# A change to a kernel

A Trainium2 kernel in raw Bass. Each change is traced through the code before it is run; then its result is given, and at the end why.

## The kernel

This version passes the check below. Parts that the changes do not touch are left out, as marked.

~~~python
from contextlib import ExitStack
import concourse.bass as bass
from concourse import mybir
ALU = mybir.AluOpType
ACT = mybir.ActivationFunctionType
AX = mybir.AxisListType
F32 = mybir.dt.float32
F16 = mybir.dt.float16
I32 = mybir.dt.int32
P = 128
RSQRT_LINKS = 12
MAGIC = 1597463007.0
def build(nc, x, ctx_t, wq, bq, wk, bk, wv, bv, wo, bo, gate_t, w_all, out):
    B, N, C = x.shape
    CK, BK = ctx_t.shape
    KV = BK // B
    E = w_all.shape[0] // 3 - 1
    HD = 16
    D = C // HD
    HF = C // P
    HH = HD // HF
    F = w_all.shape[2] // HF
    FC = F // P
    T = B * N
    NT = T // P
    GT = 4
    GC = GT * P
    NG = NT // GT
    UT = 2
    UC = UT * P
    NU = NT // UT
    UB = NU // B
    JP = 4
    CLIP = 10000.0 * D ** 0.5
    SCALE = D ** -0.5
    EPS = 1e-5
# ... lines 37 to 43 stand in the diff
        def sb(name, shape, dt):
            return ctx.enter_context(nc.sbuf_tensor(name, shape, dt))
        def sem(name):
            return ctx.enter_context(nc.semaphore(name))
        bank = [ctx.enter_context(nc.psum_tensor(f"bank{i}", [P, 512], F32)) for i in range(8)]
        x_sb = sb("x_sb", [P, NT, C], F32)
        qx = sb("qx", [P, 2, HF, T], F16)
# ... lines 51 to 55 left out
        logits = sb("logits", [P, NT, E], F32)
# ... lines 57 to 69 left out
        yd = arena[:, 0:4 * 2 * GT * C].bitcast(F32).rearrange("p (r k t c) -> p r k t c", r=2, k=TOP, t=GT)
        rows_d = nc.dram_tensor("rows_d", (T, 2 * C), F16, kind="Internal").ap()
# ... lines 72 to 78 stand in the diff
            n = 1
            for s in shape:
                n *= s
            cols = n * (2 if dt in (F32, I32) else 1)
            a = arena[0:parts, used[0]:used[0] + cols]
            used[0] += (cols + 15) // 16 * 16
            assert used[0] <= E * 3 * 2 * 1024
            if dt != F16:
                a = a.bitcast(dt)
            if len(shape) == 1:
                return a
# ... lines 90 to 95 stand in the diff
        ctx2_b = carve([B, 2, KV], F32, CK - P)
        wk_a = carve([C], F32)
        wk_b = carve([C], F32, CK - P)
        wv_a = carve([C], F32)
# ... lines 100 to 105 stand in the diff
        bk_c = carve([HF], F32)
        bv_r = carve([C], F32, 1)
        bo_r = carve([C], F32, 1)
        ones_r = carve([P], F32, 1)
        ones_f = carve([P], F32)
        bo_bc = carve([C], F32)
        k_f = carve([HF, BK], F32)
        k_h = carve([HF, BK], F16)
# ... lines 114 to 122 stand in the diff
        var_eps = carve([2, GT], F32)
        rstd = carve([2, GT], F32)
        bits = carve([2, GT], I32)
        newton = carve([2, GT], F32)
        q_sum = carve([NG * HF + HF], F32)
        flag = carve([4], F32)
# ... lines 129 to 135 stand in the diff
        xn_l = carve([2, GT, C], F16)
        xn_t = carve([2, 2, HF, GC], F16)
        q_f = carve([2, HF, GC], F32)
        v_f = carve([B, C], F32)
# ... lines 140 to 156 stand in the diff
        rk = sb("rk", [P, NT], F32)
        w1 = sb("w1", [P, NT], F32)
        w2 = sb("w2", [P, NT], F32)
# ... lines 160 to 178 left out
        const_ready = sem("const_ready")
# ... lines 180 to 185 left out
        k_copied = sem("k_copied")
# ... lines 187 to 193 left out
        ln2_link = sem("ln2_link")
# ... lines 195 to 203 left out
        bo_added = sem("bo_added")
        smax_ready = sem("smax_ready")
        smax_used = sem("smax_used")
        mcl_ready = sem("mcl_ready")
        mt_ready = sem("mt_ready")
        mt_copied = sem("mt_copied")
        flag_ready = sem("flag_ready")
        scale_ready = sem("scale_ready")
        st_scored = sem("st_scored")
        st_clipped = sem("st_clipped")
        st_ready = sem("st_ready")
        exp_ready = sem("exp_ready")
        ph_ready = sem("ph_ready")
        pl_ready = sem("pl_ready")
        pv_ready = sem("pv_ready")
        norm_link = sem("norm_link")
# ... lines 220 to 234 stand in the diff
        route_exp = sem("route_exp")
        route_in = sem("route_in")
# ... lines 237 to 247 left out
        x2_stored = [sem("x2_stored0"), sem("x2_stored1")]
# ... lines 249 to 265 left out
        yd_loaded = [sem("yd_loaded0"), sem("yd_loaded1")]
# ... lines 267 to 287 stand in the diff
            eng.wait_ge(settled, count)
            eng.wait_ge(sem_, value)
        def run_slots(eng, body):
# ... lines 291 to 295 left out
            for i in range(NS - 8, NS + 2):
                body(i // 8, i % 8)
        def has(i, ahead):
            return not isinstance(i, int) or 0 <= i + ahead < NS
# ... lines 300 to 306 stand in the diff
            link(dve.tensor_scalar(y.bitcast(I32), bit, -1.0, MAGIC, ALU.mult, ALU.add))
            for _ in range(3):
                link(dve.scalar_tensor_tensor(out=t, in0=y, scalar=-0.5, in1=y, op0=ALU.mult, op1=ALU.mult))
                link(dve.tensor_tensor(t, t, ve, ALU.mult))
                link(dve.scalar_tensor_tensor(out=y, in0=t, scalar=1.5, in1=y, op0=ALU.add, op1=ALU.mult))
        @block.sync
        def _(sp):
# ... lines 314 to 337 left out
            sp.wait_ge(const_ready, N_CONST)
            sp.dma_start(map_d.rearrange("(i p) w -> p i w", p=P),
                         pad_row).then_inc(pad_stored, 16)
            def load_w(q):
                if q >= 4:
                    sp.wait_ge(w_lo, q - 3)
                sp.dma_start(w_stage[:, q % 4, :], w_all[q]).then_inc(w_loaded[q % 4], 16)
# ... lines 345 to 359 stand in the diff
            def slot(it, s):
                i = 8 * it + s
                if has(i, 4):
                    m = (s + 4) % 8
                    if old(i, 4):
                        sp.wait_ge(y_out[s % 4], 16 * (2 * it + s // 4))
                    sp.dma_start(map_sb[:, m, :], map_d[bass.ts(i + 4, P), :]).then_inc(map_loaded[m], 16)
# ... lines 367 to 385 left out
            sp.wait_ge(out_stored, 16 * NG)
        @block.gpsimd
        def _(pool):
            pool.memset(ident[:, :], 0.0).then_inc(const_ready, 1)
# ... lines 390 to 396 stand in the diff
            pool.iota(rank[:, :], pattern=[[-1, E]], base=E, channel_multiplier=0,
                      allow_small_or_imprecise_dtypes=True).then_inc(const_ready, 1)
            pool.memset(tri[:, :], 1.0).then_inc(const_ready, 1)
            pool.memset(ones_h[:, :], 1.0).then_inc(const_ready, 1)
            pool.memset(one_et, 1.0).then_inc(const_ready, 1)
            pool.memset(pad_row, 0).then_inc(const_ready, 1)
            pool.iota(tile_step[:, :], pattern=[[P, NT]], base=0, channel_multiplier=0,
                      allow_small_or_imprecise_dtypes=True).then_inc(const_ready, 1)
            pool.iota(slot_no[:, :], pattern=[[1, NS]], base=0, channel_multiplier=0,
                      allow_small_or_imprecise_dtypes=True).then_inc(const_ready, 1)
            for k in range(TOP):
                pool.iota(slot_row[:, :, k, 0], pattern=[[P, NT]], base=0, channel_multiplier=1).then_inc(const_ready, 1)
# ... lines 409 to 415 stand in the diff
            pool.affine_select(out=ident[:, :], in_=ident[:, :], compare_op=ALU.not_equal, fill=1.0, base=0,
# ... lines 417 to 432 stand in the diff
                    n = 2 * b + s
# ... lines 434 to 436 left out
                    pool.tensor_tensor(xn_l[:, s], xn[:, s], xn_h[:, s], ALU.subtract).then_inc(xnl_ready, 1)
                    xg = x_sb[:, bass.ts(n, GT), :]
                    pool.tensor_tensor(xg, xg, bo_bc.unsqueeze(1).to_broadcast([P, GT, C]),
                                       ALU.add).then_inc(bo_added, 1)
                    for hf in range(HF):
                        pool.wait_ge(qh_ready, HF * n + hf + 1)
# ... lines 443 to 469 stand in the diff
                for k in range(TOP):
# ... lines 471 to 473 left out
            for r in range(2):
                pool.wait_ge(x2_stored[r], 16 * (NU // 2))
            pool.wait_ge(w_lo, 3 * (E + 1))
# ... lines 477 to 494 left out
        def _(act):
# ... lines 496 to 505 left out
            def phase1(b):
                loop = not isinstance(b, int)
                for s in range(2):
# ... lines 509 to 520 left out
                    for hf in range(HF):
# ... lines 522 to 524 left out
                        act.activation(q_f[:, s, hf], bank[2 + hf][:, :], ACT.Identity, bias=bq_c[:, hf:hf + 1],
                                       accum_out=q_sum[:, bass.ds(HF * n + hf, 1)]).then_inc(qf_ready, 1)
                        act.wait_ge(qf_ready, HF * n + hf + 1)
# ... lines 528 to 576 stand in the diff
            for q in range(3):
                split_hi(w_sh[:, q, 0, :], q, 1)
            act.wait_ge(route_in, 1)
            act.activation(w2[:, :], w2[:, :], ACT.Exp).then_inc(route_exp, 1)
# ... lines 581 to 586 stand in the diff
                    for hc in range(FC):
# ... lines 588 to 627 left out
        def _(dve):
            links = [0]
            def link(ins):
                links[0] += 1
# ... lines 632 to 638 stand in the diff
            dve.wait_ge(const_ready, N_CONST)
# ... lines 640 to 650 left out
            for h2 in range(2):
# ... lines 652 to 654 left out
                vh = v_hh[r].rearrange("p b (j h d) -> p b j h d", h=2, d=D)[:, :, :, h2, :]
# ... lines 656 to 658 left out
            def row_max(n, s):
                for i in range(GT):
                    for hf in range(HF):
                        dve.wait_ge(smax_ready, HF * (GT * n + i) + hf + 1)
                        dve.tensor_reduce(m_raw[:, s, i, bass.ts(hf, HH)],
                                          bank[4 + hf][:, :].rearrange("p (h k) -> p h k", h=HH),
                                          AX.X, ALU.max).then_inc(smax_used, 1)
# ... lines 666 to 672 stand in the diff
                    n = 2 * b + s
                    seen = [LN1_LINKS * n]
                    def link1(ins, hold=True):
                        seen[0] = seen[0] + 1
                        ins.then_inc(ln1_link, 1)
                        if hold:
                            dve.wait_ge(ln1_link, seen[0])
# ... lines 680 to 697 left out
            row_max(NG - 1, 1)
            dve.wait_ge(flag_ready, 1)
# ... lines 700 to 769 stand in the diff
                ins.then_inc(route_link, 1)
# ... lines 771 to 773 left out
            dve.wait_ge(lg_copied, NU)
# ... lines 775 to 910 left out
        def _(pe):
            def mm(o, a, b, first, last, check=False):
                return pe.matmul(o, a, b, start=first, stop=last, skip_group_check=not check)
# ... lines 914 to 928 left out
            THREE = ((0, 0), (0, 1), (1, 0))
# ... lines 930 to 938 left out
            def max_t(n, s):
                pe.wait_ge(mcl_ready, n + 1)
# ... lines 941 to 947 stand in the diff
                for s in range(2):
# ... lines 949 to 975 left out
            pe.wait_ge(qf_ready, NG * HF)
            mm(bank[7][:, 0:HF * NG + HF], ones_f, q_sum, True, True).then_inc(flag_ready, 1)
            max_t(NG - 1, 1)
            pe.wait_ge(mt_copied, NG)
# ... lines 980 to 1091 stand in the diff
            mm(bank[7][:, E * NT:2 * E * NT], ones_h[:, :], a_et, False, True).then_inc(count_ready, 1)
# ... lines 1093 to 1169 left out
def kernel(**inputs):
# ... lines 1171 to 1175 left out
    def rows(w):
# ... lines 1177 to 1197 left out
~~~

## The check

Each version is built for the chip and then run in the instruction-level simulator with its race detector on. The run must end, and the outputs must be finite and agree with the reference within bounds. A version can fail by a data race, a semaphore race, a deadlock, NaN or inf, wrong values, a read of memory that it has not written, or a refusal by the build. The simulator fills memory that was never written with NaN and refuses most reads of bytes that still belong to an earlier tile.

## Change 1, to the kernel above

~~~diff
--- before.py
+++ after.py
@@ -37,7 +37,8 @@
     TOP = 2
     NS = (TOP * NT + E - 1 + 7) // 8 * 8
     NGB = 6
-    OW = 2 * D + 2
+    RT = 4
+    RP = P // RT
     x_tiles = x.rearrange("b n c -> (b n) c").rearrange("(t p) c -> p t c", p=P)
     out_tiles = out.rearrange("b n c -> (b n) c").rearrange("(t p) c -> p t c", p=P)
     with ExitStack() as ctx:
@@ -72,7 +73,7 @@
         map_d = nc.dram_tensor("map_d", (NS * P, 4), I32, kind="Internal").ap()
         y_d = nc.dram_tensor("y_d", (TOP * T + NS * P, C), F32, kind="Internal").ap()
         ident = sb("ident", [P, P], F16)
-        gate_hl = sb("gate_hl", [P, 2, HF, E], F16)
+        gate_hl = sb("gate_hl", [P, HF, 2, E], F16)
         gate_f = sb("gate_f", [P, HF, E], F32)
         used = [0]
         def carve(shape, dt, parts=P):
@@ -90,6 +91,7 @@
             names = "abcde"[:len(shape)]
             return a.rearrange(f"p ({' '.join(names)}) -> p {' '.join(names)}",
                                **{k: v for k, v in zip(names, shape)})
+        loads_from = used[0]
         ctx_a = carve([BK], F32)
         ctx_b = carve([BK], F32, CK - P)
         ctx2_a = carve([B, 2, KV], F32)
@@ -100,6 +102,7 @@
         wv_b = carve([C], F32, CK - P)
         wq_f = carve([HF, C], F32)
         wo_f = carve([HF, C], F32)
+        loads_to = used[0]
         wq_hl = carve([2, HF, C], F16)
         wo_hl = carve([2, HF, C], F16)
         bq_c = carve([HF], F32)
@@ -114,9 +117,10 @@
         k_l = carve([HF, BK], F16)
         head_mask = carve([HH], F16)
         k_blk = carve([2, B, HF, HH, KV], F16)
-        v_blk_h = carve([B, HD // 2, OW], F16)
+        v_blk_h = carve([B, HD // 2, 2 * D], F16)
         v_blk_l = carve([B, HD // 2, 2 * D], F16)
-        neg_ind = carve([HD // 2, 2, KV], F16)
+        ones_blk = carve([2 * D], F16)
+        neg_ind = carve([HF, 2, KV], F16)
         m_t = carve([T], F16)
         stats = carve([2, GT, 6], F32)
         mean_var = carve([2, GT, 2], F32)
@@ -129,7 +133,7 @@
         exp_scale = carve([1], F32)
         carrier = carve([1], F32)
         m_raw = carve([2, GT, HD], F32)
-        m_cl = carve([2, GT, HD], F16)
+        m_cl = carve([2, GT, RT, RP], F16)
         shared_from = used[0]
         xn = carve([2, GT, C], F32)
         xn_h = carve([2, GT, C], F16)
@@ -140,17 +144,15 @@
         v_hh = carve([B, C], F16)
         used[0] = shared_from
         p_f = carve([4, 512], F32)
-        p_h = carve([4, 512], F16)
-        p_l = carve([4, 512], F16)
-        r_sum = carve([2, UT, HD], F32)
-        o_f = carve([2, UT, C], F32)
-        o_h = carve([2, UT, C], F16)
-        o_l = carve([2, UT, C], F16)
-        o_t = carve([2, UT, 2, HF, P], F16)
+        p_h = carve([2, 4, 512], F16)
+        p_l = carve([2, 4, 512], F16)
+        r_sum = carve([HF, UC], F32)
+        o_f = carve([2, HF, UC], F32)
+        used[0] = loads_from
+        o_hl = carve([2, 2, HF, UC], F16)
         x2 = carve([2, UT, C], F32)
         x2_hl = carve([2, UT, 2, C], F16)
-        x2_h = x2_hl[:, :, :, 0]
-        x2_l = x2_hl[:, :, :, 1]
+        assert used[0] <= loads_to
         rank = sb("rank", [P, E], F32)
         m1 = sb("m1", [P, NT], F32)
         m2 = sb("m2", [P, NT], F32)
@@ -220,15 +222,12 @@
         of_ready = sem("of_ready")
         oh_ready = sem("oh_ready")
         ol_ready = sem("ol_ready")
-        ot_ready = sem("ot_ready")
-        ot_copied = sem("ot_copied")
         y_ready = sem("y_ready")
         y_added = sem("y_added")
         x2_ready = sem("x2_ready")
         x2h_ready = sem("x2h_ready")
         x2l_ready = sem("x2l_ready")
-        x2t_ready = sem("x2t_ready")
-        x2t_copied = sem("x2t_copied")
+        x2t_got = [sem("x2t_got0"), sem("x2t_got1")]
         lg_ready = sem("lg_ready")
         lg_copied = sem("lg_copied")
         route_link = sem("route_link")
@@ -267,21 +266,16 @@
         yd_link = sem("yd_link")
         fin_ready = sem("fin_ready")
         block = ctx.enter_context(nc.Block())
-        LAST_LAG = 5
-        N_CONST = 28
+        LAST_LAG = 6
+        N_CONST = 32
         N_KV = 17
         def batches(eng, body):
             body(0)
             with eng.Fori(1, B) as b:
                 body(b)
-        def run_units(eng, body):
-            for u in range(2 * UB):
-                body(u, u % UB)
-            with eng.Fori(2, B) as b:
-                for s in range(UB):
-                    body(UB * b + s, s)
-            for s in range(LAST_LAG):
-                body(NU + s, s % UB)
+        def run_units(body):
+            for u in range(NU + LAST_LAG):
+                body(u)
         def apart(eng, sem_, value, settled, count):
             if not isinstance(value, int):
                 value = eng.to_reg(value)
@@ -300,7 +294,7 @@
         def old(u, least):
             return not isinstance(u, int) or u >= least
         def known(u, lag):
-            return not isinstance(u, int) or 0 <= u - lag < NU
+            return 0 <= u - lag < NU
         def rsqrt(dve, link, var, ve, bit, t, y):
             link(dve.tensor_scalar(ve, var, EPS, None, ALU.add))
             link(dve.tensor_scalar(bit, ve.bitcast(I32), 1, None, ALU.logical_shift_right))
@@ -345,15 +339,14 @@
             for q in range(3):
                 load_w(q)
             rows_t = rows_d.rearrange("(t p) c -> p t c", p=P)
-            def store_rows(v, s):
+            for v in range(NU):
                 sp.wait_ge(x2l_ready, v + 1)
+                for t in range(UT):
+                    sp.dma_start_transpose(
+                        qx[:, :, :, bass.ts(UT * v + t, P)].rearrange("p s h t -> p (s h) t"),
+                        x2_hl[:, v % 2, t].rearrange("p a c -> p (a c)")).then_inc(x2t_got[v % 2], 16)
                 sp.dma_start(rows_t[:, bass.ts(v, UT), :],
-                             x2_hl[:, s % 2].rearrange("p t a c -> p t (a c)")).then_inc(x2_stored[s % 2], 16)
-            for s in range(UB):
-                store_rows(s, s)
-            with sp.Fori(1, B) as b:
-                for s in range(UB):
-                    store_rows(UB * b + s, s)
+                             x2_hl[:, v % 2].rearrange("p t a c -> p t (a c)")).then_inc(x2_stored[v % 2], 16)
             for q in range(3, 3 * (E + 1)):
                 load_w(q)
             sp.wait_ge(map_stored, 16 * TOP * NT)
@@ -390,7 +383,8 @@
             pool.memset(head_mask, 1.0).then_inc(const_ready, 1)
             pool.memset(neg_ind, 0.0).then_inc(const_ready, 1)
             pool.memset(ones_r, 1.0).then_inc(const_ready, 1)
-            pool.memset(m_t.bitcast(F32), 0.0).then_inc(const_ready, 1)
+            pool.memset(m_cl, 0.0).then_inc(const_ready, 1)
+            pool.memset(ones_blk, 0.0).then_inc(const_ready, 1)
             pool.memset(ones_f, 1.0).then_inc(const_ready, 1)
             pool.memset(v_blk_h, 0.0).then_inc(const_ready, 1)
             pool.memset(v_blk_l, 0.0).then_inc(const_ready, 1)
@@ -409,7 +403,7 @@
                 pool.iota(slot_row[:, :, k, 1], pattern=[[P, NT]], base=k * T,
                           channel_multiplier=1).then_inc(const_ready, 1)
             pool.memset(slot_row[:, :, :, 3], 0).then_inc(const_ready, 1)
-            pool.wait_ge(const_ready, 20)
+            pool.wait_ge(const_ready, 21)
             pool.iota(pad_row[:, :, 1], pattern=[[P, NS]], base=TOP * T, channel_multiplier=1).then_inc(const_ready, 1)
             pool.affine_select(out=tri[:, :], in_=tri[:, :], compare_op=ALU.is_gt, fill=0.0, base=0,
                                pattern=[[1, P]], channel_multiplier=-1).then_inc(const_ready, 1)
@@ -417,16 +411,18 @@
                                pattern=[[-1, P]], channel_multiplier=1).then_inc(const_ready, 1)
             pool.affine_select(out=head_mask, in_=head_mask, compare_op=ALU.is_ge, fill=0.0, base=0,
                                pattern=[[-D, HH]], channel_multiplier=1).then_inc(const_ready, 1)
-            pool.wait_ge(const_ready, 24)
+            pool.wait_ge(const_ready, 25)
             pool.affine_select(out=head_mask, in_=head_mask, compare_op=ALU.is_ge, fill=0.0, base=D - 1,
                                pattern=[[D, HH]], channel_multiplier=-1).then_inc(const_ready, 1)
-            pool.affine_select(out=neg_ind, in_=neg_ind, compare_op=ALU.not_equal, fill=-1.0, base=0,
-                               pattern=[[-2, HD // 2], [-1, 2], [0, KV]],
-                               channel_multiplier=1).then_inc(const_ready, 1)
+            for r in range(RT):
+                rows = neg_ind[r * RP:(r + 1) * RP]
+                pool.wait_ge(const_ready, N_CONST - 6 + r)
+                pool.affine_select(out=rows, in_=rows, compare_op=ALU.not_equal, fill=-1.0, base=-2 * r,
+                                   pattern=[[-HH, HF], [-1, 2], [0, KV]],
+                                   channel_multiplier=1).then_inc(const_ready, 1)
             for h2 in range(2):
                 pool.wait_ge(const_ready, N_CONST - 2 + h2)
-                pool.memset(v_blk_h[h2 * KV:(h2 + 1) * KV, :, :, 2 * D + h2:2 * D + h2 + 1],
-                            1.0).then_inc(const_ready, 1)
+                pool.memset(ones_blk[h2 * KV:(h2 + 1) * KV, h2 * D:(h2 + 1) * D], 1.0).then_inc(const_ready, 1)
             pool.wait_ge(bo_copied, 1)
             def phase1(b):
                 for s in range(2):
@@ -443,27 +439,31 @@
                         pool.tensor_tensor(qx[:, 1, hf, bass.ts(n, GC)], q_f[:, s, hf],
                                            qx[:, 0, hf, bass.ts(n, GC)], ALU.subtract).then_inc(ql_ready, 1)
             batches(pool, phase1)
-            def phase2(u, s):
-                for jp in range(JP):
-                    k = JP * u + jp
-                    if jp == 1 and known(u, 2):
-                        par = s % 2
-                        pool.wait_ge(oh_ready, u - 1)
-                        if old(u, 4):
-                            pool.wait_ge(ot_ready, u - 3)
-                        pool.tensor_tensor(o_l[:, par], o_f[:, par], o_h[:, par], ALU.subtract).then_inc(ol_ready, 1)
-                    if jp == 2 and known(u, 4):
-                        par = s % 2
-                        pool.wait_ge(x2h_ready, u - 3)
-                        if old(u, 6):
-                            pool.wait_ge(x2t_ready, u - 5)
-                        pool.tensor_tensor(x2_l[:, par], x2[:, par], x2_h[:, par], ALU.subtract).then_inc(x2l_ready, 1)
+            def unit(u):
+                if known(u, 2):
+                    v = u - 2
+                    pool.wait_ge(oh_ready, v + 1)
+                    if v >= 2:
+                        pool.wait_ge(y_ready, v - 1)
+                    pool.tensor_tensor(o_hl[:, v % 2, 1], o_f[:, v % 2], o_hl[:, v % 2, 0],
+                                       ALU.subtract).then_inc(ol_ready, 1)
+                for r in range(RT):
                     if known(u, 0):
+                        k = RT * u + r
                         pool.wait_ge(ph_ready, k + 1)
-                        if old(u, 1):
-                            pool.wait_ge(pv_ready, k - 3)
-                        pool.tensor_tensor(p_l[:, jp], p_f[:, jp], p_h[:, jp], ALU.subtract).then_inc(pl_ready, 1)
-            run_units(pool, phase2)
+                        if u >= 2:
+                            pool.wait_ge(pv_ready, u - 1)
+                        pool.tensor_tensor(p_l[:, u % 2, r], p_f[:, r], p_h[:, u % 2, r],
+                                           ALU.subtract).then_inc(pl_ready, 1)
+                    if r == 1 and known(u, 5):
+                        v = u - 5
+                        pool.wait_ge(x2h_ready, v + 1)
+                        if v >= 2:
+                            pool.wait_ge(x2t_got[v % 2], 16 * UT * (v // 2))
+                            pool.wait_ge(x2_stored[v % 2], 16 * (v // 2))
+                        pool.tensor_tensor(x2_hl[:, v % 2, :, 1], x2[:, v % 2], x2_hl[:, v % 2, :, 0],
+                                           ALU.subtract).then_inc(x2l_ready, 1)
+            run_units(unit)
             pool.wait_ge(pad_stored, 16)
             pool.wait_ge(place_ready, 1)
             for t in range(NT):
@@ -528,49 +528,47 @@
                         act.copy(qx[:, 0, hf, bass.ts(n, GC)], q_f[:, s, hf]).then_inc(qh_ready, 1)
                     if loop or s == 1:
                         act.wait_ge(mt_ready, n)
-                        act.copy(m_t[0:HD, bass.ts(n - 1, GC)], bank[6][0:HD, 0:256].bitcast(F16)).then_inc(mt_copied, 1)
+                        act.copy(m_t[:, bass.ts(n - 1, GC)], bank[6][:, 0:256].bitcast(F16)).then_inc(mt_copied, 1)
             batches(act, phase1)
             act.wait_ge(mt_ready, NG)
-            act.copy(m_t[0:HD, bass.ts(NG - 1, GC)], bank[6][0:HD, 0:256].bitcast(F16)).then_inc(mt_copied, 1)
+            act.copy(m_t[:, bass.ts(NG - 1, GC)], bank[6][:, 0:256].bitcast(F16)).then_inc(mt_copied, 1)
             act.wait_ge(scale_ready, 1)
-            def phase2(u, s):
-                for jp in range(JP):
-                    k = JP * u + jp
-                    if jp == 0 and known(u, 2):
-                        act.wait_ge(of_ready, u - 1)
-                        if old(u, 4):
-                            act.wait_ge(ot_ready, u - 3)
-                        act.copy(o_h[:, s % 2], o_f[:, s % 2]).then_inc(oh_ready, 1)
-                    if jp == 0 and known(u, 4):
-                        act.wait_ge(x2_ready, u - 3)
-                        if old(u, 6):
-                            act.wait_ge(x2t_ready, u - 5)
-                            act.wait_ge(x2_stored[s % 2], 8 * (u - s % 2 - 4))
-                        act.copy(x2_h[:, s % 2], x2[:, s % 2]).then_inc(x2h_ready, 1)
-                    if jp == 1 and known(u, 5):
-                        act.wait_ge(x2t_ready, u - 4)
-                        for t in range(UT):
-                            i = act.copy(qx[:, :, :, bass.ts(UT * (u - 5) + t, P)],
-                                         bank[6][:, 256 * t:256 * t + 256].bitcast(F16).rearrange(
-                                             "p (s h q) -> p s h q", s=2, h=HF))
-                        i.then_inc(x2t_copied, 1)
-                    if jp == 3 and known(u, 2):
-                        act.wait_ge(ot_ready, u - 1)
-                        if old(u, 4):
-                            act.wait_ge(y_ready, u - 3)
-                        act.copy(o_t[:, s % 2], bank[6][:, :].bitcast(F16).rearrange(
-                            "p (t s h q) -> p t s h q", t=UT, s=2, h=HF)).then_inc(ot_copied, 1)
-                    if known(u, 0):
-                        act.wait_ge(st_ready, k + 1)
-                        if old(u, 1):
-                            act.wait_ge(pl_ready, k - 3)
-                        act.activation(p_f[:, jp], bank[jp][:, :], ACT.Exp,
-                                       scale=exp_scale).then_inc(exp_ready, 1)
-                        act.wait_ge(exp_ready, k + 1)
-                        if old(u, 1):
-                            act.wait_ge(pv_ready, k - 3)
-                        act.copy(p_h[:, jp], p_f[:, jp]).then_inc(ph_ready, 1)
-            run_units(act, phase2)
+            def exps(u, r):
+                k = RT * u + r
+                act.wait_ge(st_ready, k + 1)
+                if u >= 1:
+                    act.wait_ge(pl_ready, k - 3)
+                act.activation(p_f[:, r], bank[r][:, :], ACT.Exp, scale=exp_scale).then_inc(exp_ready, 1)
+            def cast_p(u, r):
+                k = RT * u + r
+                act.wait_ge(exp_ready, k + 1)
+                if u >= 2:
+                    act.wait_ge(pv_ready, u - 1)
+                act.copy(p_h[:, u % 2, r], p_f[:, r]).then_inc(ph_ready, 1)
+            def unit(u):
+                if known(u, 0):
+                    exps(u, 0)
+                    exps(u, 1)
+                    cast_p(u, 0)
+                    exps(u, 2)
+                    cast_p(u, 1)
+                    exps(u, 3)
+                    cast_p(u, 2)
+                    cast_p(u, 3)
+                if known(u, 1):
+                    v = u - 1
+                    act.wait_ge(of_ready, v + 1)
+                    if v >= 2:
+                        act.wait_ge(y_ready, v - 1)
+                    act.copy(o_hl[:, v % 2, 0], o_f[:, v % 2]).then_inc(oh_ready, 1)
+                if known(u, 4):
+                    v = u - 4
+                    act.wait_ge(x2_ready, v + 1)
+                    if v >= 2:
+                        act.wait_ge(x2t_got[v % 2], 16 * UT * (v // 2))
+                        act.wait_ge(x2_stored[v % 2], 16 * (v // 2))
+                    act.copy(x2_hl[:, v % 2, :, 0], x2[:, v % 2]).then_inc(x2h_ready, 1)
+            run_units(unit)
             def split_hi(w, q, turn):
                 act.wait_ge(w_loaded[q], 16 * turn)
                 act.copy(w, w_stage[:, q, :]).then_inc(w_hi, 1)
@@ -581,6 +579,7 @@
             act.wait_ge(lg_copied, NU)
             for r in range(2):
                 act.wait_ge(x2_stored[r], 16 * (NU // 2))
+                act.wait_ge(x2t_got[r], 16 * UT * (NU // 2))
             def shared(gp, split):
                 loop = not isinstance(gp, int) or gp > 0
                 for s in range(2):
@@ -632,7 +631,7 @@
                 ins.then_inc(dve_link, 1)
                 dve.wait_ge(dve_link, links[0])
             dve.wait_ge(kv_loaded, 16 * N_KV)
-            for w, hl in ((wq_f, wq_hl), (wo_f, wo_hl), (gate_f[:, :, :], gate_hl[:, :, :, :])):
+            for w, hl in ((wq_f, wq_hl), (wo_f, wo_hl), (gate_f[:, :, :], gate_hl[:, :, :, :].rearrange("p h s e -> p s h e"))):
                 link(dve.tensor_copy(hl[:, 0], w))
                 dve.tensor_tensor(hl[:, 1], w, hl[:, 0], ALU.subtract).then_inc(proj_split, 1)
             dve.wait_ge(k_copied, HF)
@@ -666,7 +665,8 @@
                 dve.wait_ge(smax_used, HF * GT * (n + 1))
                 if not (isinstance(n, int) and n < 1):
                     dve.wait_ge(mt_ready, n)
-                dve.tensor_scalar(m_cl[:, s], m_raw[:, s], -CLIP, CLIP, ALU.max, ALU.min).then_inc(mcl_ready, 1)
+                dve.tensor_scalar(m_cl[:, s, :, :, 0:HD], m_raw[:, s].unsqueeze(2).to_broadcast([P, GT, RT, HD]),
+                                  -CLIP, CLIP, ALU.max, ALU.min).then_inc(mcl_ready, 1)
             def phase1(b):
                 loop = not isinstance(b, int)
                 for s in range(2):
@@ -700,70 +700,93 @@
             link(dve.tensor_reduce(flag[:, 0:1], bank[7][:, 0:HF * NG + HF], AX.X, ALU.add))
             link(dve.tensor_tensor(flag[:, 1:2], flag[:, 0:1], flag[:, 0:1], ALU.is_equal))
             dve.tensor_scalar(exp_scale, flag[:, 1:2], SCALE, None, ALU.mult).then_inc(scale_ready, 1)
-            LN2_LINKS = 2 * UT + RSQRT_LINKS
-            def phase2(u, s):
-                seen = [LN2_LINKS * (u - 3)]
-                def link2(ins, hold=True):
-                    seen[0] = seen[0] + 1
-                    ins.then_inc(ln2_link, 1)
-                    if hold:
-                        dve.wait_ge(ln2_link, seen[0])
-                for jp in range(JP):
-                    k = JP * u + jp
-                    par = (s + 1) % 2
-                    if jp == 1 and known(u, 3):
-                        dve.wait_ge(y_ready, u - 2)
-                        xu = x_sb[:, bass.ts(u - 3, UT), :]
-                        if isinstance(u, int) and u == 3:
-                            dve.wait_ge(bo_added, NG)
-                        ins = dve.tensor_tensor(xu, xu, bank[7][:, :].rearrange("p (t c) -> p t c", t=UT), ALU.add)
-                        ins.then_inc(y_added, 1)
-                        apart(dve, y_added, u - 2, k_copied, HF)
-                        for t in range(UT):
-                            link2(dve.bn_stats(stats[:, par, t], x_sb[:, bass.ds(UT * (u - 3) + t, 1), :].squeeze(1)),
-                                  t == UT - 1)
-                    if jp == 2 and known(u, 3):
-                        dve.memset(carrier, 0.0)
-                        for t in range(UT):
-                            link2(dve.bn_aggr(mean_var[:, par, t], stats[:, par, t]), t == UT - 1)
-                        rsqrt(dve, link2, mean_var[:, par, 0:UT, 1], var_eps[:, par, 0:UT],
-                              bits[:, par, 0:UT], newton[:, par, 0:UT], rstd[:, par, 0:UT])
-                    if jp == 3 and known(u, 3):
-                        if old(u, 5):
-                            dve.wait_ge(x2l_ready, u - 4)
-                        for t in range(UT):
-                            ins = dve.tensor_scalar(x2[:, par, t], x_sb[:, bass.ds(UT * (u - 3) + t, 1), :].squeeze(1),
-                                                    mean_var[:, par, t, 0:1], rstd[:, par, t:t + 1],
-                                                    ALU.subtract, ALU.mult)
-                        ins.then_inc(x2_ready, 1)
-                    if jp == 3 and known(u, 1):
-                        dve.wait_ge(pv_ready, JP * u)
-                        for t in range(UT):
-                            ins = dve.reciprocal(r_sum[:, par, t].rearrange("p (j h) -> p j h", h=2),
-                                                 bank[4 + t][:, 0:HD // 2 * OW].rearrange(
-                                                     "p (j w) -> p j w", w=OW)[:, :, 2 * D:OW])
-                        ins.then_inc(norm_link, 1)
-                        dve.wait_ge(norm_link, u)
-                        if old(u, 3):
-                            dve.wait_ge(ol_ready, u - 2)
-                        for t in range(UT):
-                            ins = dve.tensor_tensor(
-                                o_f[:, par, t].rearrange("p (j h d) -> p j h d", j=HD // 2, h=2),
-                                bank[4 + t][:, 0:HD // 2 * OW].rearrange("p (j w) -> p j w", w=OW)
-                                [:, :, 0:2 * D].rearrange("p j (h d) -> p j h d", h=2),
-                                r_sum[:, par, t].rearrange("p (j h) -> p j h", h=2).unsqueeze(3)
-                                .to_broadcast([P, HD // 2, 2, D]), ALU.mult)
-                        ins.then_inc(of_ready, 1)
-                    if known(u, 0):
-                        dve.wait_ge(st_scored, k + 1)
-                        dve.tensor_scalar(bank[jp][:, :], bank[jp][:, :], CLIP, -CLIP, ALU.min,
-                                          ALU.max).then_inc(st_clipped, 1)
-                    if jp == 3 and known(u, 5):
-                        dve.wait_ge(lg_ready, u - 4)
-                        dve.tensor_copy(logits[:, bass.ts(u - 5, UT), :],
-                                        bank[7][:, 0:UT * E].rearrange("p (t e) -> p t e", t=UT)
-                                        ).then_inc(lg_copied, 1)
-            run_units(dve, phase2)
+            LN2_LINKS = 4 * UT + RSQRT_LINKS
+            def clip(u, r):
+                if known(u, 0):
+                    dve.wait_ge(st_scored, RT * u + r + 1)
+                    dve.tensor_scalar(bank[r][:, :], bank[r][:, :], CLIP, -CLIP, ALU.min,
+                                      ALU.max).then_inc(st_clipped, 1)
+            def normalise(v):
+                dve.wait_ge(pv_ready, v + 1)
+                dve.reciprocal(r_sum, bank[5][:, :].rearrange("p (h t) -> p h t", h=HF)).then_inc(norm_link, 1)
+                dve.wait_ge(norm_link, v + 1)
+                if v >= 2:
+                    dve.wait_ge(ol_ready, v - 1)
+                dve.tensor_tensor(o_f[:, v % 2], bank[4][:, :].rearrange("p (h t) -> p h t", h=HF),
+                                  r_sum, ALU.mult).then_inc(of_ready, 1)
+            def link2(q, i, ins, hold=True):
+                ins.then_inc(ln2_link, 1)
+                if hold:
+                    dve.wait_ge(ln2_link, LN2_LINKS * q + i)
+            def residual(v):
+                q = v // 2
+                dve.wait_ge(y_ready, v + 1)
+                if v == 0:
+                    dve.wait_ge(bo_added, NG)
+                xu = x_sb[:, bass.ts(v, UT), :]
+                dve.tensor_tensor(xu, xu, bank[6][:, :].rearrange("p (t c) -> p t c", t=UT),
+                                  ALU.add).then_inc(y_added, 1)
+                dve.wait_ge(y_added, v + 1)
+                for t in range(UT):
+                    link2(q, 0, dve.bn_stats(stats[:, q % 2, UT * (v % 2) + t], x_sb[:, UT * v + t, :]), False)
+            def newton_step(q, n):
+                par = q % 2
+                at = 4 * UT + 3 * (n + 1)
+                t, y, ve = newton[:, par], rstd[:, par], var_eps[:, par]
+                link2(q, at + 1, dve.scalar_tensor_tensor(out=t, in0=y, scalar=-0.5, in1=y,
+                                                          op0=ALU.mult, op1=ALU.mult))
+                link2(q, at + 2, dve.tensor_tensor(t, t, ve, ALU.mult))
+                link2(q, at + 3, dve.scalar_tensor_tensor(out=y, in0=t, scalar=1.5, in1=y,
+                                                          op0=ALU.add, op1=ALU.mult))
+            def rstd_first(q):
+                par, at = q % 2, 4 * UT
+                dve.wait_ge(ln2_link, LN2_LINKS * q + 2 * UT)
+                dve.memset(carrier, 0.0)
+                for t in range(2 * UT):
+                    link2(q, at, dve.bn_aggr(mean_var[:, par, t], stats[:, par, t]), t == 2 * UT - 1)
+                link2(q, at + 1, dve.tensor_scalar(var_eps[:, par], mean_var[:, par, :, 1], EPS, None, ALU.add))
+                link2(q, at + 2, dve.tensor_scalar(bits[:, par], var_eps[:, par].bitcast(I32), 1, None,
+                                                   ALU.logical_shift_right))
+                link2(q, at + 3, dve.tensor_scalar(rstd[:, par].bitcast(I32), bits[:, par], -1.0, MAGIC,
+                                                   ALU.mult, ALU.add))
+            def norm2(v):
+                par = v // 2 % 2
+                if v >= 2:
+                    dve.wait_ge(x2l_ready, v - 1)
+                for t in range(UT):
+                    i = UT * (v % 2) + t
+                    ins = dve.tensor_scalar(x2[:, v % 2, t], x_sb[:, UT * v + t, :],
+                                            mean_var[:, par, i, 0:1], rstd[:, par, i:i + 1],
+                                            ALU.subtract, ALU.mult)
+                ins.then_inc(x2_ready, 1)
+            def unit(u):
+                q = (u - 4) // 2
+                both = u % 2 == 0 and 0 <= q < NU // 2
+                if both:
+                    rstd_first(q)
+                clip(u, 0)
+                if both:
+                    newton_step(q, 0)
+                clip(u, 1)
+                if both:
+                    newton_step(q, 1)
+                clip(u, 2)
+                if both:
+                    newton_step(q, 2)
+                clip(u, 3)
+                if known(u, 4):
+                    norm2(u - 4)
+                if known(u, 1):
+                    normalise(u - 1)
+                if known(u, 2):
+                    residual(u - 2)
+                if known(u, 6):
+                    v = u - 6
+                    dve.wait_ge(lg_ready, v + 1)
+                    dve.tensor_reduce(logits[:, bass.ts(v, UT), :],
+                                      bank[7][:, 0:UT * 2 * E].rearrange("p (t s e) -> p t e s", t=UT, s=2),
+                                      AX.X, ALU.add).then_inc(lg_copied, 1)
+            run_units(unit)
             rl = [0]
             def link3(ins):
                 rl[0] += 1
@@ -941,7 +964,8 @@
                 if not (isinstance(n, int) and n == 0):
                     pe.wait_ge(mt_copied, n)
                 for i in range(GT):
-                    ins = pe.transpose(bank[6][0:HD, 64 * i:64 * i + 64].bitcast(F16), m_cl[:, s, i], ident[:, :])
+                    ins = pe.transpose(bank[6][:, 64 * i:64 * i + 64].bitcast(F16),
+                                       m_cl[:, s, i].rearrange("p r h -> p (r h)"), ident[:, :])
                 ins.then_inc(mt_ready, 1)
             def phase1(b):
                 loop = not isinstance(b, int)
@@ -980,112 +1004,77 @@
             pe.wait_ge(ql_ready, NG * HF)
             pe.wait_ge(vblk_ready, 4)
             pe.wait_ge(scale_ready, 1)
-            def scores(u, b, jp):
-                k = JP * u + jp
-                if not isinstance(u, int) or u > 0:
-                    pe.wait_ge(exp_ready, k - 3)
-                for j2 in range(2):
-                    j = 2 * jp + j2
-                    hf, r = divmod(j, HH // 2)
+            def scores(u):
+                if u > 0:
+                    pe.wait_ge(exp_ready, RT * u)
+                for hf in range(HF):
                     for i, (a, c) in enumerate(THREE):
-                        ins = mm(bank[jp][:, bass.ts(j2, UC)],
-                                 k_blk[:, a, bass.ds(b, 1), hf, 2 * r:2 * r + 2, :].rearrange("p a h k -> p (a h k)"),
-                                 qx[:, c, hf, bass.ts(u, UC)], j2 == 0 and i == 0, False)
-                ins.then_inc(st_scored, 1)
-            def subtract_max(u, jp):
-                k = JP * u + jp
-                pe.wait_ge(st_clipped, k + 1)
-                for j2 in range(2):
-                    ins = mm(bank[jp][:, bass.ts(j2, UC)],
-                             neg_ind[:, 2 * jp + j2].rearrange("p a k -> p (a k)"),
-                             m_t[:, bass.ts(u, UC)], False, True)
+                        for r in range(RT):
+                            rows = slice(r * RP, (r + 1) * RP)
+                            ins = mm(bank[r][:, bass.ts(hf, UC)],
+                                     k_blk[rows, a, u // UB, hf, 2 * r:2 * r + 2, :].rearrange("p h k -> p (h k)"),
+                                     qx[rows, c, hf, bass.ts(u, UC)], hf == 0 and i == 0, False)
+                            if hf == HF - 1 and i == 2:
+                                ins.then_inc(st_scored, 1)
+            def subtract_max(u, r):
+                pe.wait_ge(st_clipped, RT * u + r + 1)
+                rows = slice(r * RP, (r + 1) * RP)
+                for hf in range(HF):
+                    ins = mm(bank[r][:, bass.ts(hf, UC)], neg_ind[rows, hf].rearrange("p a k -> p (a k)"),
+                             m_t[rows, bass.ts(u, UC)], False, True)
                 ins.then_inc(st_ready, 1)
-            def weigh(u, b, jp):
-                k = JP * u + jp
-                pe.wait_ge(pl_ready, k + 1)
-                if jp == 0 and (not isinstance(u, int) or u > 0):
+            def weigh(u):
+                pe.wait_ge(pl_ready, RT * (u + 1))
+                if u > 0:
                     pe.wait_ge(of_ready, u)
-                for j2 in range(2):
-                    j = 2 * jp + j2
-                    for t in range(UT):
-                        c = bass.ds(j2 * UC + t * P, P)
-                        vh = v_blk_h[:, bass.ds(b, 1), j, :].squeeze(1)
-                        vl = v_blk_l[:, bass.ds(b, 1), j, :].squeeze(1)
-                        mm(bank[4 + t][:, j * OW:j * OW + OW], p_h[:, jp, c], vh, j == 0, False)
-                        mm(bank[4 + t][:, j * OW:j * OW + OW], p_l[:, jp, c], vh, False, False)
-                        ins = mm(bank[4 + t][:, j * OW:j * OW + 2 * D], p_h[:, jp, c], vl, False, True)
+                par, b = u % 2, u // UB
+                for hf in range(HF):
+                    for i, (v, p) in enumerate(((v_blk_h, p_h), (v_blk_h, p_l), (v_blk_l, p_h))):
+                        for r in range(RT):
+                            mm(bank[4][r * RP:(r + 1) * RP, bass.ts(hf, UC)], v[:, b, RT * hf + r, :],
+                               p[:, par, r, bass.ts(hf, UC)], hf == 0 and i == 0, i == 2)
+                    for i, p in enumerate((p_h, p_l)):
+                        for r in range(RT):
+                            ins = mm(bank[5][r * RP:(r + 1) * RP, bass.ts(hf, UC)], ones_blk,
+                                     p[:, par, r, bass.ts(hf, UC)], hf == 0 and i == 0, i == 1)
                 ins.then_inc(pv_ready, 1)
-            def step_of(k_u, jp, back):
-                if jp >= back:
-                    return k_u, jp - back
-                return k_u - 1, jp - back + JP
-            def unit(u, s, b, b_prev):
-                for jp in range(JP):
-                    if known(u, 0):
-                        scores(u, b, jp)
-                    v, q = step_of(u, jp, 1)
-                    if known(v, 0):
-                        subtract_max(v, q)
-                    v, q = step_of(u, jp, 3)
-                    if known(v, 0):
-                        weigh(v, b if jp >= 3 else b_prev, q)
-                    if jp == 0 and known(u, 5):
-                        pe.wait_ge(x2l_ready, u - 4)
-                        if known(u, 3):
-                            pe.wait_ge(ot_copied, u - 2)
-                        else:
-                            pe.wait_ge(x2t_copied, u - 5)
-                        for t in range(UT):
-                            for sp_ in range(2):
-                                for hf in range(HF):
-                                    c = ((t * 2 + sp_) * HF + hf) * 64
-                                    ins = pe.transpose(bank[6][:, c:c + 64].bitcast(F16),
-                                                       (x2_h, x2_l)[sp_][:, (s + 1) % 2, t, bass.ts(hf, P)],
-                                                       ident[:, :])
-                        ins.then_inc(x2t_ready, 1)
-                    if jp == 0 and known(u, 3):
-                        pe.wait_ge(ot_copied, u - 2)
-                        if old(u, 6):
-                            pe.wait_ge(lg_copied, u - 5)
-                        for t in range(UT):
-                            for i, (a, c) in enumerate(THREE):
-                                for hf in range(HF):
-                                    ins = mm(bank[7][:, bass.ts(t, C)], o_t[:, (s + 1) % 2, t, c, hf], wo_hl[:, a, hf],
-                                             t == 0 and i == 0 and hf == 0, i == 2 and hf == HF - 1)
-                        ins.then_inc(y_ready, 1)
-                    if jp == 2 and known(u, 2):
-                        pe.wait_ge(ol_ready, u - 1)
-                        if known(u, 5):
-                            pe.wait_ge(x2t_copied, u - 4)
-                        elif old(u, 3):
-                            pe.wait_ge(ot_copied, u - 2)
-                        for t in range(UT):
-                            for sp_ in range(2):
-                                for hf in range(HF):
-                                    c = ((t * 2 + sp_) * HF + hf) * 64
-                                    ins = pe.transpose(bank[6][:, c:c + 64].bitcast(F16),
-                                                       (o_h, o_l)[sp_][:, s % 2, t, bass.ts(hf, P)], ident[:, :])
-                        ins.then_inc(ot_ready, 1)
-                    if jp == 2 and known(u, 5):
-                        pe.wait_ge(x2t_copied, u - 4)
-                        if known(u, 3):
-                            pe.wait_ge(y_added, u - 2)
-                        else:
-                            pe.wait_ge(lg_copied, u - 5)
-                        for t in range(UT):
-                            for i, (a, c) in enumerate(THREE + ((1, 1),)):
-                                for hf in range(HF):
-                                    ins = mm(bank[7][:, bass.ts(t, E)], qx[:, c, hf, bass.ts(UT * (u - 5) + t, P)],
-                                             gate_hl[:, a, hf, :], t == 0 and i == 0 and hf == 0,
-                                             i == 3 and hf == HF - 1)
-                        ins.then_inc(lg_ready, 1)
-            for u in range(2 * UB):
-                unit(u, u % UB, u // UB, (u - 1) // UB if u else 0)
-            with pe.Fori(2, B) as b:
-                for s in range(UB):
-                    unit(UB * b + s, s, b, b if s > 0 else b - 1)
-            for s in range(LAST_LAG):
-                unit(NU + s, s % UB, B, B - 1)
+            def project(u):
+                pe.wait_ge(ol_ready, u + 1)
+                if u > 0:
+                    pe.wait_ge(y_added, u)
+                for t in range(UT):
+                    for i, (a, c) in enumerate(THREE):
+                        for hf in range(HF):
+                            ins = mm(bank[6][:, bass.ts(t, C)], o_hl[:, u % 2, c, hf, bass.ts(t, P)], wo_hl[:, a, hf],
+                                     t == 0 and i == 0 and hf == 0, i == 2 and hf == HF - 1)
+                ins.then_inc(y_ready, 1)
+            def gate(u):
+                pe.wait_ge(x2t_got[u % 2], 16 * UT * (u // 2 + 1))
+                if u > 0:
+                    pe.wait_ge(lg_copied, u)
+                for t in range(UT):
+                    for c in range(2):
+                        for hf in range(HF):
+                            ins = mm(bank[7][:, bass.ts(t, 2 * E)], qx[:, c, hf, bass.ts(UT * u + t, P)],
+                                     gate_hl[:, hf].rearrange("p s e -> p (s e)"), t == 0 and c == 0 and hf == 0,
+                                     c == 1 and hf == HF - 1)
+                ins.then_inc(lg_ready, 1)
+            def unit(u):
+                if known(u, 0):
+                    scores(u)
+                    subtract_max(u, 0)
+                if known(u, 1):
+                    weigh(u - 1)
+                if known(u, 0):
+                    subtract_max(u, 1)
+                    subtract_max(u, 2)
+                if known(u, 2):
+                    project(u - 2)
+                if known(u, 0):
+                    subtract_max(u, 3)
+                if known(u, 6):
+                    gate(u - 6)
+            run_units(unit)
             pe.wait_ge(pick_ready, 1)
             a_et = pick_et.rearrange("p e t -> p (e t)")
             mm(bank[7][:, 0:E * NT], tri[:, :], a_et, True, True)
~~~

### Trace

1. The hunks, in order.
- Constants: `OW` goes; `RT = 4`, `RP = 32`.
- `gate_hl` becomes `[P, HF, 2, E]`.
- `loads_from`/`loads_to` bracket `ctx_a` to `wo_f`.
- `v_blk_h` loses its ones columns; `ones_blk` is added; `neg_ind` is per `HF`; `m_cl` becomes `[2, GT, RT, RP]`.
- `p_h`, `p_l` are doubled; `r_sum`, `o_f` become channel-major; `o_hl`, `x2`, `x2_hl` move onto the loads.
- Semaphores `ot_*`, `x2t_ready`, `x2t_copied` go; `x2t_got[2]` comes. `LAST_LAG = 6`, `N_CONST = 32`, and units are unrolled.
- SP: DMA transposes of `x2_hl` into `qx`.
- Pool: constants, and the low halves of o, p and x2.
- ACT: full-height `m_t`, exps/casts, `o_hl`, `x2_hl`, an extra `x2t_got` wait.
- DVE: gate split, replicated maxima, clip/normalise/residual/paired LN2/logits.
- PE: row-tiled scores, column-tiled weigh, project on bank 6, gate on bank 7.

2. Shapes. The `(t c)` view of a 512-column bank with `UT = 2` gives C = 256, so HF = 2, D = 16, HH = 8. `2*KV = 128` output partitions give KV = 64.

3. `const_ready`. Does 32 match? Increments before the first inner wait: ident 1; head_mask, neg_ind, ones_r, m_cl, ones_blk, ones_f, v_blk_h, v_blk_l make 9; rank, tri, ones_h, one_et, pad_row, tile_step, slot_no make 16; four `slot_row` iotas 20; the last memset 21. `wait_ge(const_ready, 21)` matches. pad_row, tri, ident, head_mask give 25, matching the second wait. head_mask gives 26. neg_ind waits on 26, 27, 28, 29 and reaches 30. ones_blk waits on 30, 31 and reaches 32. Exact, and each partial rewrite follows its memset by a wait, which Pool's independent cores require.

4. Is `neg_ind` right? For rows 32r.., the filled entries satisfy `-2r + p - 8hf - a = 0` with p local to the slice: p = 8hf + 2r + a, the head number. After the transpose of `m_cl`, row 32r+h of `m_t` holds head h. Heads 2r, 2r+1 of half hf are the ones bank[r] holds. This agrees if the affine pattern counts partitions from the operand's first one; the Trainium skill does not say. Rows 16 to 31 of each block are zero on both sides: `pool.memset(m_cl, 0.0)` is waited for by DVE through N_CONST, and ACT now writes all 128 rows of `m_t`, so dropping its memset leaves nothing unwritten.

5. Scores. Contracting 32 rows at r*32: channels 32r..32r+31 are heads 2r and 2r+1 of the half, so no other head's channels are needed. Different row tiles of one tiling mode must not write one bank and quadrant at once; tile r writes only `bank[r]`. Start is set at `hf == 0 and i == 0`, clearing bank[r] on all quadrants; hf = 1 finds its bits clear and overwrites. `subtract_max` without start adds onto the DVE-clipped data because the bits are set (the Trainium skill, PSUM page). It uses the same row tile and bank. `st_scored` for r increments in r order: 4u+r+1 as `clip` waits.

6. Weigh. Row tiles are full; outputs are at partitions 32r of banks 4 and 5, different column tiles of one bank, which the TensorE guidance quoted on the PSUM page allows. `hf == 0 and i == 0` clears only quadrant r. Output row 32r+16h+d in half hf is channel 128hf+32r+16h+d, matching `wo_hl[:, a, hf]`. `ones_blk` replicates each head's sum over its 16 rows, so `r_sum` lines up with `o_f`. Each vector op takes one PSUM input.

7. Reuse of p. `exps(u,r)` waits `pl_ready` k-3, so p_f[r] of unit u-1 has been consumed. `cast_p` and Pool wait `pv_ready` u-1 (weigh(u-2) done) for the same parity. `weigh(u)` waits `of_ready` u before rewriting banks 4 and 5. Closed.

8. Does the loads overlay fit, and is it dead? `o_hl` 2048 + `x2` 2048 + `x2_hl` 2048 = 6144 columns. Loads: 12*64*B + 2048 + 2048. The old `Fori(2, B)` implies B of at least 3, so at least 6400. The assert holds. Readers of these inputs (projections, splits) precede `scale_ready` and the first `of_ready`, by the DVE's own order and the PE's waits. The shared region now ends at 4096+4096+4096+1024+2048 = 15360, under xn..q_f's 16384; PE waits `ql_ready` NG*HF before phase 2. A suspicion: `used[0]` is left inside the loads, so a later carve would alias them. `one_et` and `pad_row` are defined in lines left out; the next printed line is an `sb`. It stays open, but a carve there before the change would have aliased `v_f`, so it is improbable.

9. `ln2_link` per pair q: 4 bn_stats, 4 bn_aggr, 3, 9 = 20 = `LN2_LINKS`. q = 0: wait 4 at u = 4 (residual(0) at u = 2, residual(1) at u = 3), aggr to 8, then 9, 10, 11; Newton 12..14, 15..17, 18..20. Residual(2) comes at the end of u = 4, after 20. For q = 1 the wait is 24. A middle trip q = 3 starts at 64: residuals at u = 8, 9, rstd at u = 10. Last pair: u = NU+2, norm2(NU-1) at NU+3, gate at NU+5, inside `range(NU + 6)`.

10. The transposes. Source `[128 tokens, (a c)]`, 512 fp16; destination `[p, (s h), t]`, the s stride being HF times the h stride, so the grouping is legal. Element a*256+hf*128+p goes to (s=a, h=hf), the same order as the old PE transposes. 2-byte, SBUF destination, SP queue, 256-byte offsets: legal by the DMA page; all printed transposes are on one stream. Could two DMAs on one semaphore meet a wait early? Waits are for 32*(v//2+1) on a parity; unit v+2's DMAs come only after `x2l_ready` v+3, which Pool gives after waiting 32*(v//2+1). Only the pair being waited for is in flight. `x2_stored` is guarded in the same way. `qx` of unit v is read by scores(v), which precedes x2 of v through the clip chain.

11. Can the order lock at unit u? DVE clips before it normalises, needing from other engines only scores(u), which needs `exp_ready` 4u. PE then subtracts r = 0 and weighs u-1 (`pl_ready` 4u, Pool's unit u-1). Project(u-2) needs `ol_ready` u-1, Pool's first item in u, fed by ACT's end of u-1, fed by normalise(u-2) in u-1. Residual(u-2) waits project(u-2), issued before subtract_max(u,3), whose clip is done. Pool's x2l(u-5) needs ACT's end of u-1. norm2(u-4) waits `x2l_ready` u-5, Pool's u-1. gate(u-6) needs transposes from Pool's u-1. No cycle. At u = 0, 1 the `known` guards skip the missing stages.

12. Project and gate. Bank 6: start at t=0; `y_added` u guards its reuse; `mt_copied` NG guards the first write. Gate: 32 or fewer columns per two tiles, (hi+lo)(hi+lo) split over s; the reduce over `p t e s` sums s. The DVE split writes `gate_hl` through `p s h e`, consistent with `gate_hl[:, hf]`. `lg_copied` u guards bank 7. The flag's read of bank 7 precedes `scale_ready`.

13. End of phase 2. The arena is reused by weights; ACT waits `lg_copied`, `x2_stored` and now `x2t_got`. The low halves' writers are in lines left out but follow `w_hi` by their purpose.

14. Weighing. No certain fault is found. The riskiest new access is the DMA transpose reading `x2_hl` while its slot is refilled; `wait_ge(x2t_got[v % 2], 16 * UT * (v // 2))` in both ACT and Pool closes it. What remains is the builder's acceptance of the transpose form, the partition base of the affine select, and hidden carves. The forecast is a pass.

Verdict before the run: it passes the check (chance of passing: 76 in 100).

### Result

The version passed the check.

## Why change 1 passed

A near version failed with a data race:

~~~text
RaceCondition: Serialization hazard (Pool instruction with Q7 core 2 reading SBUF partitions 32-47 then Pool instruction with Q7 core 0 reading SBUF partitions 32-47): the earlier instruction is Pool instruction #31 and engine Pool is only synchronized with Pool instructions through #30 when the current instruction issues; two Q7 cores both reading, or both writing, the same 16 SBUF partitions at the same time can corrupt data and hang the Pool engine (seen on trn2 hardware). Make the Pool engine wait for the earlier instruction's completion before it issues the current one.
Earlier instruction:
[cut]
~~~

From that version to this one:

~~~diff
--- before.py
+++ after.py
@@ -417,8 +417,10 @@
             for r in range(RT):
                 rows = neg_ind[r * RP:(r + 1) * RP]
+                pool.wait_ge(const_ready, N_CONST - 6 + r)
                 pool.affine_select(out=rows, in_=rows, compare_op=ALU.not_equal, fill=-1.0, base=-2 * r,
                                    pattern=[[-HH, HF], [-1, 2], [0, KV]],
                                    channel_multiplier=1).then_inc(const_ready, 1)
             for h2 in range(2):
+                pool.wait_ge(const_ready, N_CONST - 2 + h2)
                 pool.memset(ones_blk[h2 * KV:(h2 + 1) * KV, h2 * D:(h2 + 1) * D], 1.0).then_inc(const_ready, 1)
             pool.wait_ge(bo_copied, 1)
~~~

The place that could most easily have broken is the Pool constant setup. `neg_ind` was filled by one full-height `affine_select`; it is now filled by four, on slices starting at partitions 0, 32, 64 and 96. The message states the deciding rule: two Q7 cores must not both read, or both write, the same 16 partitions in unordered Pool instructions. Cores count from the operand's start partition, so partitions 32-47 belong to core 2 for a start of 0 and to core 0 for a start of 32.

The near version lacks both waits shown. Its message reports core 2, then core 0, reading 32-47. The likely pair is the second `head_mask` `affine_select`, full height from 0, and the `neg_ind` select for r = 1. The r = 0 slice has only 32 partitions, so it has no core 2 share.

Here `pool.wait_ge(const_ready, N_CONST - 6 + r)` waits for 26, 27, 28 and 29, so every earlier counted Pool instruction has finished before the start moves. `pool.wait_ge(const_ready, N_CONST - 2 + h2)` waits for 30 and 31 before the `ones_blk` memsets at starts 0 and 64. Before the change `neg_ind` needed no such waits because its start was 0, and the partial `v_blk_h` memsets already had the second wait.

On a chip. No chip run of this version is shown, and a pass in the simulator leaves that open.

The trace in hindsight. The forecast was right. Step 3 decided it: it recounted 21, 25, 26 to 30 and 32 correctly and noted the waits, but explained them only by "each partial rewrite follows its memset by a wait", which it put down to Pool's independent cores. The memsets were already covered by the wait for 25; the moving start partition was not considered. Step 14 ranked the DMA transpose as riskiest instead. Step 12's "32 or fewer columns" is a guess, since E is not printed. The pass settles, for build and simulator, the transpose form and the possible hidden carves in step 8. Steps 8 and 13 rested on left-out lines. One ground in step 8 does not follow from the printed sizes: the old phase 2 carves ended 18560 columns past `shared_from`, while `v_f` ends at 16384 + 512*B, so a carve there would have met `v_f` only for B of 5 or more; for B of 3 or 4 it would have met `v_hh` instead.

To carry over. When one full-height Pool instruction is split into slices with different start partitions, check that Pool waits for its preceding instructions before each slice, even where the two touch different tensors: the core serving a partition changes with the start.
